# Retuned step tables for the PE side uses, token-slot scatters and next-batch layernorm in a software-pipelined attention and MoE kernel

A Trainium2 kernel in raw Bass, reviewed for correctness before it was run.

## The reference

~~~python
import numpy as np
import jax
import jax.numpy as jnp
def _softmax(x, axis=-1):
    return jax.nn.softmax(x, axis=axis)
def _gelu(x):
    return jax.nn.gelu(x, approximate=True)
def _silu(x):
    return jax.nn.silu(x)
def _sigmoid(x):
    return jax.nn.sigmoid(x)
def _layernorm(x, axis=-1, eps=1e-05):
    m = jnp.mean(x, axis=axis, keepdims=True)
    v = jnp.var(x, axis=axis, keepdims=True)
    return (x - m) / jnp.sqrt(v + eps)
def _scatter_add(tgt, idx, src, axis=0):
    return tgt.at[idx].add(src)
def _segment_sum(src, seg, n):
    return jax.ops.segment_sum(src, seg, n)
kernel_name = 'mk_flamingo_gated_d1_seqx_r4_e9f7d0'
def setup_inputs(seed: int=0):
    np.random.seed(seed)
    _w = jnp.asarray
    def _rec_inputs():
        import jax
        import jax.numpy as jnp
        _rk = jax.random.key(seed)
        x = -0.0002928 + 1 * jax.random.normal(jax.random.fold_in(_rk, 1), (4, 512, 256), jnp.float32)
        _lenS = 512 - jax.random.randint(jax.random.fold_in(_rk, 7), (4,), 0, max(1, 512 // 4) + 1, jnp.int32)
        _lenS2 = 512 - jax.random.randint(jax.random.fold_in(_rk, 8), (4,), 0, max(1, 512 // 4) + 1, jnp.int32)
        _ctx_1024P = jax.random.normal(jax.random.fold_in(_rk, 11), (4, 16, 256), jnp.float32)
        _ctx_1024c = jax.random.dirichlet(jax.random.fold_in(_rk, 511), 0.3 * jnp.ones((16,), jnp.float32), (4, 512))
        _ctx_1024t = jnp.einsum('bsk,bkd->bsd', _ctx_1024c, _ctx_1024P)
        _ctx_1024t = _ctx_1024t * jax.lax.rsqrt(jnp.mean(jnp.square(_ctx_1024t)) + 1e-12) * 0.953939
        ctx_1024 = -1.39393e-06 + 0.999914 * (_ctx_1024t + 0.3 * jax.random.normal(jax.random.fold_in(_rk, 611), (4, 512, 256), jnp.float32))
        _validS = jnp.arange(512)[None, :] < _lenS[:, None]
        _validS2 = jnp.arange(512)[None, :] < _lenS2[:, None]
        _causal = jnp.tril(jnp.ones((512, 512), dtype=bool))
        mask_Bx1xSxS2_ik1 = jnp.where(jnp.broadcast_to(_validS2[:, None, None, :], (4, 1, 512, 512)), 1, 0).astype(jnp.int32)
        _g = jax.random.normal(jax.random.fold_in(_rk, 9001), (2, 1), jnp.float32)
        _g = jnp.sign(_g) * jnp.maximum(jnp.abs(_g), 1.0) + (_g == 0) * 1.0
        g_xattn = _g[0]
        g_ffn = _g[1]
        return (x, ctx_1024, mask_Bx1xSxS2_ik1, g_xattn, g_ffn)
    x, ctx_1024, mask_Bx1xSxS2_ik1, g_xattn, g_ffn = _rec_inputs()
    def _L0_xattn_setup():
        import jax, jax.numpy as jnp
        import numpy as np
        B, S, E, H = (2, 512, 256, 16)
        D = E // H
        key = jax.random.key(seed)
        ks = jax.random.split(key, 14)
        inp = {'query': jax.random.normal(ks[0], (B, S, E), jnp.float32), 'key': jax.random.normal(ks[1], (B, S, E), jnp.float32), 'value': jax.random.normal(ks[2], (B, S, E), jnp.float32), 'adj': jax.random.normal(ks[3], (S, S), jnp.float32), 'mask': jax.random.randint(ks[4], (B, 1, S, S), 0, 2, jnp.int32)}
        sc = 1.0 / np.sqrt(E)
        inp['Wq'] = jax.random.normal(ks[5], (E, E), jnp.float32) * sc
        inp['bq'] = jax.random.normal(ks[6], (E,), jnp.float32) * sc
        inp['Wk'] = jax.random.normal(ks[7], (E, E), jnp.float32) * sc
        inp['bk'] = jax.random.normal(ks[8], (E,), jnp.float32) * sc
        inp['Wv'] = jax.random.normal(ks[9], (E, E), jnp.float32) * sc
        inp['bv'] = jax.random.normal(ks[10], (E,), jnp.float32) * sc
        inp['Wo'] = jax.random.normal(ks[11], (E, E), jnp.float32) * sc
        inp['bo'] = jax.random.normal(ks[12], (E,), jnp.float32) * sc
        return inp
    _L0_xattn_all = _L0_xattn_setup()
    _L0_xattn_in = {k: v for k, v in _L0_xattn_all.items() if k in ('adj', 'Wq', 'bq', 'Wk', 'bk', 'Wv', 'bv', 'Wo', 'bo')}
    del _L0_xattn_all
    def _L0_ffn_setup():
        import jax, jax.numpy as jnp
        import numpy as np
        B, S, H, E, DFF = (4, 1024, 256, 8, 1024)
        key = jax.random.key(seed)
        k0, k1, k2, k3 = jax.random.split(key, 4)
        hidden_states = jax.random.normal(k0, (B, S, H), dtype=jnp.float32)
        gate_w = jax.random.normal(k1, (E, H), dtype=jnp.float32) * 0.02
        w1 = jax.random.normal(k2, (E, H, DFF), dtype=jnp.float32) * 0.02
        b1 = jnp.zeros((E, DFF), dtype=jnp.float32)
        w2 = jax.random.normal(k3, (E, DFF, H), dtype=jnp.float32) * 0.02
        b2 = jnp.zeros((E, H), dtype=jnp.float32)
        return {'hidden_states': hidden_states, 'gate_w': gate_w, 'w1': w1, 'b1': b1, 'w2': w2, 'b2': b2}
    _L0_ffn_all = _L0_ffn_setup()
    _L0_ffn_in = {k: v for k, v in _L0_ffn_all.items() if k in ('gate_w', 'w1', 'b1', 'w2', 'b2')}
    del _L0_ffn_all
    return {'x': x, 'ctx_1024': ctx_1024, 'mask_Bx1xSxS2_ik1': mask_Bx1xSxS2_ik1, 'g_xattn': g_xattn, 'g_ffn': g_ffn, 'L0_xattn_adj': _L0_xattn_in['adj'], 'L0_xattn_Wq': _L0_xattn_in['Wq'], 'L0_xattn_bq': _L0_xattn_in['bq'], 'L0_xattn_Wk': _L0_xattn_in['Wk'], 'L0_xattn_bk': _L0_xattn_in['bk'], 'L0_xattn_Wv': _L0_xattn_in['Wv'], 'L0_xattn_bv': _L0_xattn_in['bv'], 'L0_xattn_Wo': _L0_xattn_in['Wo'], 'L0_xattn_bo': _L0_xattn_in['bo'], 'L0_ffn_gate_w': _L0_ffn_in['gate_w'], 'L0_ffn_w1': _L0_ffn_in['w1'], 'L0_ffn_b1': _L0_ffn_in['b1'], 'L0_ffn_w2': _L0_ffn_in['w2'], 'L0_ffn_b2': _L0_ffn_in['b2']}
def reference(x, ctx_1024, mask_Bx1xSxS2_ik1, g_xattn, g_ffn, L0_xattn_adj, L0_xattn_Wq, L0_xattn_bq, L0_xattn_Wk, L0_xattn_bk, L0_xattn_Wv, L0_xattn_bv, L0_xattn_Wo, L0_xattn_bo, L0_ffn_gate_w, L0_ffn_w1, L0_ffn_b1, L0_ffn_w2, L0_ffn_b2):
    import jax
    import jax.numpy as jnp
    def _L0_xattn_ref(query, key, value, adj, mask, Wq, bq, Wk, bk, Wv, bv, Wo, bo):
        import jax, jax.numpy as jnp
        import numpy as np
        B, S, E, H = (2, 512, 256, 16)
        D = E // H
        b, s, _ = query.shape
        def heads(x, W, bias):
            y = jnp.einsum('bse,ef->bsf', x, W.T) + bias
            return y.reshape(b, s, H, D).transpose(0, 2, 1, 3)
        Q = heads(query, Wq, bq)
        K = heads(key, Wk, bk)
        V = heads(value, Wv, bv)
        scores = jnp.einsum('bhqd,bhkd->bhqk', Q, K) / jnp.sqrt(jnp.float32(D))
        scores = scores + adj[None, None, :, :]
        scores = jnp.where(mask == 0, jnp.float32(-jnp.inf), scores)
        weights = jax.nn.softmax(scores, axis=-1)
        out = jnp.einsum('bhqk,bhkd->bhqd', weights, V)
        out = out.transpose(0, 2, 1, 3).reshape(b, s, E)
        return jnp.einsum('bse,ef->bsf', out, Wo.T) + bo
    def _L0_ffn_ref(hidden_states, gate_w, w1, b1, w2, b2):
        import jax, jax.numpy as jnp
        import numpy as np
        B, S, H, E, DFF = (4, 1024, 256, 8, 1024)
        b, s, h = hidden_states.shape
        x = hidden_states.reshape(-1, h)
        gate_logits = x @ gate_w.T
        gate_probs = jax.nn.softmax(gate_logits, axis=-1)
        expert_idx = jnp.argmax(gate_probs, axis=-1)
        expert_w = jnp.take_along_axis(gate_probs, expert_idx[:, None], axis=1)[:, 0]
        out = jnp.zeros_like(x)
        n_experts = w1.shape[0]
        for e in range(n_experts):
            ye = jax.nn.relu(x @ w1[e] + b1[e]) @ w2[e] + b2[e]
            sel = (expert_idx == e)[:, None]
            out = out + jnp.where(sel, ye * expert_w[:, None], 0.0)
        return out.reshape(b, s, h)
    x = x + jnp.tanh(g_xattn[0]) * _L0_xattn_ref(_layernorm(x, axis=-1), ctx_1024, ctx_1024, L0_xattn_adj, mask_Bx1xSxS2_ik1, L0_xattn_Wq, L0_xattn_bq, L0_xattn_Wk, L0_xattn_bk, L0_xattn_Wv, L0_xattn_bv, L0_xattn_Wo, L0_xattn_bo)
    x = x + jnp.tanh(g_ffn[0]) * _L0_ffn_ref(_layernorm(x, axis=-1), L0_ffn_gate_w, L0_ffn_w1, L0_ffn_b1, L0_ffn_w2, L0_ffn_b2)
    return x
_drawn_inputs = setup_inputs
def setup_inputs(seed=0):
    import zlib
    import numpy as np
    out = dict(_drawn_inputs(seed))
    spreads = {'L0_ffn_b1': (0.0, 0.8), 'L0_ffn_b2': (0.0, 0.445)}
    factors = {'L0_xattn_bq': 5.13, 'L0_xattn_bk': 8.0}
    for name, (base, spread) in spreads.items():
        noise = np.random.default_rng([zlib.crc32(name.encode()), seed]).standard_normal(out[name].shape)
        drawn = base * np.exp(spread * noise) if base else spread * noise
        out[name] = jnp.asarray(drawn.astype(out[name].dtype))
    for name, factor in factors.items():
        out[name] = (out[name] * factor).astype(out[name].dtype)
    return out
~~~

## The kernel before

This version passed the check below.

Parts that the change does not touch are left out, as marked.

~~~python
from contextlib import ExitStack
import concourse.bass as bass
from concourse import mybir
ALU = mybir.AluOpType
ACT = mybir.ActivationFunctionType
AX = mybir.AxisListType
F32 = mybir.dt.float32
BF16 = mybir.dt.bfloat16
I32 = mybir.dt.int32
ds = bass.ds
P = 128
EPS = 1e-5
SHUT = 1e28
BIG = 3e38
K_PARTS = (3, 3, 2)
PAIRS = sum(K_PARTS)
def build(nc, x, ctx_in, mask, g_xattn, g_ffn, adj, Wq, bq, Wk, bk, Wv, bv, Wo, bo,
          gate_w, w1, b1, w2, b2, out):
    B, S, E = x.shape
    X, _, DFF = w1.shape
    D = P // PAIRS
    H = E // D
    QT = S // P
    EC = E // P
    FC = DFF // P
    TOK = B * S
    NT = TOK // P
    SLOTS = NT + X - 1
    SLOTS_R = SLOTS + SLOTS % 2
    KNOWN = TOK - TOK // B
    EARLY = -(-(KNOWN - X * (P - 1)) // P)
    LATE = SLOTS - EARLY
    LATE_R = SLOTS_R - EARLY
    EROWS = 3
    EOUT = 4
    assert LATE % 2 == 0
    HG = 4
    NG = H // HG
    QH = 2
    GROUPS = QH * NG
    QPG = QT // QH
    TPG = QPG * HG
    TILES = GROUPS * TPG
    HALF = S // QH
    VW = 32
    HALF_ORDER = (0, 2, 1, 3)
    NQ = P // (HG * D)
    assert (D, H, E, S, NQ) == (16, 16, 256, 512, 2)
    NB = 6
    NS = 3
    NTB = 2
    LT = 4
    LE = 4
    LP = LE + 1
    LO = LP + QT
    LAG = LO + 1
    FIRST_ACT = (5, 3, 0, 0)
    ACT_SHIFTS = (3, 6)
    def act_shifts(n):
        return n // 8 * len(ACT_SHIFTS) + sum(1 for i in range(n % 8) if i in ACT_SHIFTS)
    def pool_shifts(n):
        return n - act_shifts(n)
    def before(n, bufs):
        t = n % TILES
        if t >= bufs:
            return n - bufs
        if n < TILES:
            return None
        return n - t - 1 - (TILES - 1 - t) % bufs
    PRO = ["Wq", "Wk", "small", "next x", "next x", "next ctx", "next ctx", "next q", "next k", "next q", "next k",
           "Wv", "Wo", "gate"]
    PRE = len(PRO)
    FIRST_NEXT = PRO.index("next x")
    NEXT = 8
    TAIL_A = [(15, "heads", 0), (18, "heads", 1), (23, "turn", 0), (25, "turn", 1), (29, "out", 0),
              (33, "out", 1), (38, "normed", 0), (41, "normed", 1), (43, "gate", (0, 1)), (51, "rank", 0)]
    USES = sorted([(10, "values", 0), (11, "values", 1)] + TAIL_A
                  + [(12, "next x", 0), (14, "next x", 1), (17, "next ctx", 0), (19, "next ctx", 1),
                     (21, "next q", 0), (26, "next k", 0), (30, "next q", 1), (35, "next k", 1)]
                  + [(45, "heads", 2), (46, "heads", 3), (50, "turn", 2), (52, "turn", 3), (53, "out", 2),
                     (56, "out", 3), (61, "normed", 2), (63, "gate", (2,)), (64, "normed", 3),
                     (66, "gate", (3,))], key=lambda use: use[0])
    LAST_USES = sorted([(10, "values", 0), (11, "values", 1), (13, "heads", 0), (14, "heads", 1), (16, "turn", 0),
                        (18, "turn", 1), (20, "out", 0), (22, "out", 1), (27, "normed", 0), (29, "normed", 1),
                        (31, "gate", (0, 1)), (39, "rank", 0), (45, "heads", 2), (46, "heads", 3), (48, "turn", 2),
                        (50, "turn", 3), (52, "out", 2), (54, "out", 3), (59, "normed", 2), (61, "gate", (2,)),
                        (62, "normed", 3), (64, "gate", (3,))], key=lambda use: use[0])
    NEXT_USES = [(k, w, a) for k, w, a in USES if w.startswith("next")]
    ACT_AT, VE_AT, ACT_QK_AT, VE_QK_AT = 1, 1, 2, 3
    OUT_STATS_AT = VE_AT + 1
    OUT_RSTD = ({32: 0, 36: 1, 56: 2, 59: 3}, {23: 0, 25: 1, 55: 2, 57: 3})
    ROW_STEPS = ({36: 0, 39: 1, 59: 2, 63: 3}, {25: 0, 27: 1, 57: 2, 59: 3})
    SHIFT_STEP, EXP_STEP, PICK_STEPS = (45, 33), (46, 34), ((47, 48, 49), (35, 36, 37))
    STATS_STEPS, RSTD_STEP, NORM_STEPS = (61, 62, 64, 65), 66, (67, 69, 71, 73)
    CAST_STEPS = {n + VE_QK_AT + 1: (i, w, a) for i, (n, w, a) in enumerate(USES)
                  if w in ("next q", "next k")}
    SPLIT_STEPS = {n + 1: use for n, use in CAST_STEPS.items()}
    SLOT_STEPS, SCATTERED_STEP = ((53, 55, 57, 59), (41, 43, 45, 47)), (72, 60)
    TABLE_STEPS = (41, 42, 43, 44, 45, 48, 49, 50, 51, 52, 57, 58)
    INDEX_STEP, NORMED_STEPS = TILES - 5, (TILES - 5, TILES - 2)
    ABS_STEPS = {29: 0, 34: 1, 40: 2, 45: 3}
    SHUT_STEPS = {31: 0, 36: 1, 44: 2, 48: 3}
    FIRST_ABS_STEPS, FIRST_SHUT_STEPS = {1: 2, 4: 3}, {2: 2, 5: 3}
    MASK_STEPS, LATE_MASK_STEPS = {42: 0, 44: 1}, {13: 2, 15: 3}
    WV_STEP, WO_STEP, GATE_STEP, FIRST_NORM_STEPS = 3, 6, 8, (2, 3, 4, 5)
    assert min(USES)[0] >= LAG and max(USES)[0] + 3 < LAG + TILES
    PER = len(USES)
    LAST_SHIFT = len(LAST_USES) - PER
    assert PER % 2 == 0 and len(NEXT_USES) == NEXT
    def at_step(uses, n):
        return [(i, w, a) for i, (k, w, a) in enumerate(uses) if k == n]
    def ready(b, i):
        return b * PER + (PRE + i + 1)
    def free(b, i):
        return b * (PER // 2) + (PRE + i) // 2
    def first_next(j):
        return FIRST_NEXT + j - PRE
    def setup_at(what):
        return PRO.index(what) - PRE
    with ExitStack() as st:
        def sb(name, shape, dt=F32):
            return st.enter_context(nc.sbuf_tensor(name, shape, dt))
        def sem(name):
            return st.enter_context(nc.semaphore(name))
        w2s = sb("w2s", [P, X, FC, E])
        stack = w2s[:].rearrange("p x c e -> p (x c e)").bitcast(BF16).rearrange(
            "p (b t h s) -> p b t h s", b=2, t=2, h=H)
        pt = sb("pt", [P, 2, QT, HG, HALF])
        pt_flat = pt[:].rearrange("p a c j q -> p (a c j q)")
        wraw = pt_flat[:, QT * HG * HALF:QT * HG * HALF + 4 * EC * E].rearrange("p (w m e) -> p w m e", w=4, m=EC)
        w1s = pt_flat.rearrange("p (u k f) -> p u k f", u=4, k=EC)
        prob = sb("prob", [P, NB, S])
        negmax = sb("negmax", [P, NB])
        vals = sb("vals", [P, QT, H, VW])
        o_sb = sb("o_sb", [P, NG, QH, HALF])
        adjm = sb("adjm", [P, QT, S])
        adjr = sb("adjr", [P, QT, S])
        shut = sb("shut", [P, 1])
        maski = sb("maski", [P, QT, S], I32)
        xcin = sb("xcin", [P, 2, QT, E])
        xin, cin = xcin[:, 0], xcin[:, 1]
        xT = sb("xT", [P, EC, S])
        cT = sb("cT", [P, EC, S])
        parts = sb("parts", [P, 2, 3, EC, S], BF16)
        rest = sb("rest", [P, S])
        wT = sb("wT", [P, 4, EC, E])
        minus_half = sb("minus_half", [P, QT])
        ident = sb("ident", [P, P])
        stats = sb("stats", [P, QT, 6])
        mv = sb("mv", [P, QT, 2])
        rstd = sb("rstd", [P, QT])
        early = prob[:].rearrange("p n s -> p (n s)")
        rowsm = early[0:X * FC, 3 * E:3 * E + P]
        rowsq = early[0:2 * EC, 4 * E:4 * E + P]
        rowsp = early[0:2 * EC, 4 * E + P:5 * E].rearrange("c (g d h) -> c g d h", g=NQ, d=D)
        colsm = sb("colsm", [P, X * FC + 4])
        gateT = sb("gateT", [P, EC, X])
        bvb = sb("bvb", [P, E])
        bob = sb("bob", [P, E])
        gr = sb("gr", [P, 2])
        tg = sb("tg", [P, 2])
        logit = sb("logit", [P, QT, X])
        b1c = colsm[:, 0:X * FC]
        bqc = colsm[:, X * FC:X * FC + EC]
        bkc = colsm[:, X * FC + EC:X * FC + 2 * EC]
        rows = sb("rows", [P, 2, 2 * E])
        xres = sb("xres", [P, 2, E])
        attn = sb("attn", [P, 2, E])
        atT = sb("atT", [P, 2, EC, P])
        x2T = sb("x2T", [P, 2, EC, P])
        zrow = atT[0:1, 0].rearrange("p c q -> p (c q)")
        gate_r = attn[0:X, 0]
        b2b = maski[:].rearrange("p t s -> p (t s)").bitcast(F32).rearrange("p (x e) -> p x e", x=X)
        hT = adjm[:].rearrange("p t s -> p (t s)").rearrange("p (u c t) -> p u c t", u=2, c=FC)
        xgT = xT[:].rearrange("p k (u t) -> p u k t", u=4)[:, 0:2]
        orow = cT[:, 0].rearrange("p (u e) -> p u e", u=2)
        eout = cT[:].rearrange("p k s -> p (k s)").rearrange("p (u e) -> p u e", u=EOUT)
        spare = parts[:].rearrange("p t a m s -> p (t a m s)").bitcast(F32)
        ew1 = [adjr[:].rearrange("p t s -> p (t s)").rearrange("p (k f) -> p k f", k=EC),
               spare[:, 0:EC * DFF].rearrange("p (k f) -> p k f", k=EC),
               xcin[:].rearrange("p w t e -> p (w t e)").rearrange("p (k f) -> p k f", k=EC), w1s[:, 3]]
        erow = [(spare[:, EC * DFF + 2 * E * u:EC * DFF + 2 * E * u + E],
                 spare[:, EC * DFF + 2 * E * u + E:EC * DFF + 2 * E * (u + 1)]) for u in range(2)]
        erow.append((xT[:, 0, S - E:S], xT[:, 1, S - E:S]))
        ytmp = cT[:, 1].rearrange("p (u e) -> p u e", u=2)
        rinv = sb("rinv", [P, 2, H])
        st2 = sb("st2", [P, 2, 6])
        mv2 = sb("mv2", [P, 2, 2])
        rstd2 = sb("rstd2", [P, 2])
        ids = sb("ids", [P, B + 1, QT], I32)
        pair = sb("pair", [P, QT, 2], I32)
        posi = sb("posi", [P, QT], I32)
        empty = sb("empty", [P, TOK * X // P, 2], I32)
        slots = sb("slots", [P, SLOTS_R, 2], I32)
        eid = sb("eid", [P, SLOTS_R], I32)
        base_i = sb("base_i", [P, SLOTS_R], I32)
        gidx = sb("gidx", [P, 2], I32)
        eidx = sb("eidx", [P, EARLY], I32)
        least, done, stepd = (sb(n, [P, X]) for n in ("least", "done", "stepd"))
        xidx = sb("xidx", [P, 2], I32)
        sidx = sb("sidx", [P, 2], I32)
        ltri = sb("ltri", [P, P], BF16)
        ones = sb("ones", [P, P], BF16)
        onehot = sb("onehot", [P, QT, X], BF16)
        seven = sb("seven", [P, X])
        region = sb("region", [P, X])
        region0 = sb("region0", [P, X])
        thr = sb("thr", [P, NT])
        slotn = sb("slotn", [P, SLOTS_R])
        live = sb("live", [P, B + 1])
        dead = sb("dead", [P, B + 1])
        iot = sb("iot", [P, SLOTS_R], I32)
        key, place = (sb(n, [P, QT, X]) for n in ("key", "place"))
        mx, sm, em, km, wt, posf = (sb(n, [P, QT]) for n in ("mx", "sm", "em", "km", "wt", "posf"))
        cnt, tiles, end, end2, span = (sb(n, [P, X]) for n in ("cnt", "tiles", "end", "end2", "span"))
        cmp_t = sb("cmp_t", [P, X, NT])
        cmp_s = sb("cmp_s", [P, SLOTS_R, X])
        ef, bf = sb("ef", [P, SLOTS_R]), sb("bf", [P, SLOTS_R])
        bank = [st.enter_context(nc.psum_tensor(f"bank{i}", [P, 512], F32)) for i in range(8)]
        sc_bank, tr_bank, pv_bank, sp_bank = bank[0:NS], bank[NS:NS + NTB], bank[5], bank[6:8]
        x1_d = nc.dram_tensor("x1_d", [TOK + 1, E], F32, kind="Internal").ap()
        xn_d = nc.dram_tensor("xn_d", [TOK + 1, E], F32, kind="Internal").ap()
        slot_d = nc.dram_tensor("slot_d", [X * TOK + P, 2], I32, kind="Internal").ap()
        x_v = x.rearrange("b (t p) e -> b p t e", p=P)
        c_v = ctx_in.rearrange("b (t p) e -> b p t e", p=P)
        m_v = mask.rearrange("b o (t p) s -> b p (o t) s", p=P)
        adj_v = adj.rearrange("(t p) s -> p t s", p=P)
        xt_v = x.rearrange("b (t p) e -> (b t) p e", p=P)
        out_v = out.rearrange("b s e -> (b s) e")
        w1_v = w1.rearrange("x (k p) f -> x p k f", p=P)
        (s_small, s_gatew, s_bcast, s_x, s_ctx, s_mask, s_const, s_m, s_stat, s_mv, s_rstd,
         s_xn, s_p0, s_rest, s_p1, s_parts, s_stack, s_adjm, s_penal, s_v, s_score,
         s_xT, s_masked, s_shact, s_shpool, s_trans, s_cact, s_abs, s_pv, s_osb, s_tg, s_vinit) = [
            sem(n) for n in (
                "small", "gatew", "bcast", "x", "ctx", "mask", "const", "m", "stat", "mv",
                "rstd", "xn", "p0", "rest", "p1", "parts", "stack", "adjm", "penal", "v",
                "score", "xT", "masked", "shact", "shpool", "trans", "cact", "abs", "pv", "osb", "tg", "vinit")]
        s_wraw = [sem(f"wraw{w}") for w in range(4)]
        s_waited = [sem("waited0"), sem("waited1")]
        t_x, t_out = ([sem(f"{n}{k}") for k in range(2)] for n in ("t_xres", "t_out"))
        s_adj, s_perm, s_issued = sem("adj"), sem("perm"), sem("issued")
        s_first = [sem(f"first{g}") for g in range(NG)]
        r_fill, f_free = sem("r_fill"), sem("f_free")
        s_eps, t_eps, s_half = sem("eps"), sem("t_eps"), sem("half")
        s_md = [sem("md0"), sem("md1")]
        (t_rinv, t_attn, t_atT, t_x1, t_stat, t_mv, t_rstd, t_row, t_x2T, t_rowfree, r_dve, t_ones) = [
            sem("t_" + n) for n in (
                "rinv", "attn", "atT", "x1", "stat", "mv", "rstd", "row", "x2T", "rowfree", "r_dve", "ones")]
        (r_exp, r_sub, r_oh, r_pair, r_scat, r_free, r_ids, r_init, r_eid, r_w2,
         r_b2, r_mx, r_st, r_wt) = [sem("r_" + n) for n in (
             "exp", "sub", "oh", "pair", "scat", "free", "ids", "init", "eid",
             "w2", "b2", "mx", "st", "wt")]
        r_slots = [sem("r_slots0"), sem("r_slots1")]
        (f_xt, f_xgT, f_h, f_hT, f_y, f_tmp, f_out, f_gi, f_xi, f_si) = [
            sem("f_" + n) for n in ("xt", "xgT", "h", "hT", "y", "tmp", "out", "gi", "xi", "si")]
        e_dve, e_eid, e_slots, e_idx = (sem("e_" + n) for n in ("dve", "eid", "slots", "idx"))
        e_w1 = [sem(f"e_w1{u}") for u in range(len(ew1))]
        e_row, e_x1 = ([sem(f"e_{n}{u}") for u in range(EROWS)] for n in ("row", "x1"))
        e_sc = [sem(f"e_sc{u}") for u in range(EOUT)]
        f_w1 = [sem("f_w1_0"), sem("f_w1_1")]
        f_row = [sem("f_row0"), sem("f_row1")]
        f_x1 = [sem("f_x1_0"), sem("f_x1_1")]
        f_sc = [sem("f_sc0"), sem("f_sc1")]
        def xg_bank(u):
            return bank[0][:, u * E:(u + 1) * E]
        def h_bank(u, c):
            return bank[1 + 2 * u + c // 4][:, (c % 4) * P:(c % 4 + 1) * P]
        def y_bank(u):
            return bank[5 + u][:, 0:E]
        def early_y_bank(s):
            return y_bank(0 if s == 1 else s % 2)
        block = st.enter_context(nc.Block(no_gpsimd_drain=True))
        def wait_apart(eng, s, value):
            eng.wait_ge(s, value)
            eng.sem_inc(s_waited[eng is nc.vector], 1)
        FIRST = 16 * 2 * PAIRS
        STACKED = NQ * FIRST
        def place_of(h):
            m, near = divmod(h, H // EC)
            return near * EC + m
        def stack_in(eng, par, t, g, m0, m1, ranks, done):
            pairs = [(q, k) for q, n in enumerate(K_PARTS) for k in range(n)]
            for rank in ranks:
                a = pairs[rank][t]
                eng.dma_start(
                    stack[rank:P:PAIRS, par, t, g * HG * EC:(g + 1) * HG * EC].rearrange(
                        "p o (h m) s -> p (o h) m s", m=EC)[:, :, m0:m1].rearrange("p h m s -> p h (m s)"),
                    parts[g * (P // NQ):(g + 1) * (P // NQ), t, a, m0:m1].rearrange("p m s -> p (m s)")).then_inc(done, 16)
        def heads_of(g):
            return g % NG if g < NG else HALF_ORDER[g % NG]
        def tile_of(n):
            g, r = divmod(n % TILES, TPG)
            qh, hg = g // NG, heads_of(g)
            q2, j = divmod(r, HG)
            return g, qh * QPG + q2, q2, hg * HG + j, j
        @block.sync
        def _(sp):
            def load_w(n):
# ... lines 299 to 440 left out
        def _(po):
# ... lines 442 to 544 left out
            def step(b, n, last=False):
# ... lines 546 to 550 left out
                if n in OUT_RSTD[last]:
                    tail_rstd(b, OUT_RSTD[last][n])
                if n == SLOT_STEPS[last][0]:
                    pairs(b)
                if n in SLOT_STEPS[last]:
                    to_slots(SLOT_STEPS[last].index(n))
                if n == SCATTERED_STEP[last]:
                    slots_written(b)
                if n in LATE_MASK_STEPS:
# ... lines 560 to 562 left out
                if last:
# ... lines 564 to 567 left out
                    return
                if n == RSTD_STEP and b + 2 < B:
                    norm(b + 2)
                if n in CAST_STEPS:
# ... lines 572 to 650 left out
        def _(pe):
# ... lines 652 to 718 left out
            def tail_use(b, i, what, k):
                if what == "rank":
                    pe.wait_ge(r_oh, b + 1)
                    o = bank_free(b, i)
# ... lines 723 to 732 left out
                    return
                if what == "gate":
                    pe.wait_ge(t_x2T, b * 4 + k[-1] + 1)
                    o = bank_free(b, i)
# ... lines 737 to 742 left out
                u = k % 2
                if what == "heads":
                    o = bank_free(b, i)
                    for a in range(NG):
                        mm = pe.transpose(o[:, a * P:(a + 1) * P], o_sb[:, a, int(k < 2), u * P:(u + 1) * P],
                                          ident[:])
                if what == "turn":
                    pe.wait_ge(t_attn, b * 4 + k + 1)
                    o = bank_free(b, i)
                    for c in range(EC):
                        mm = pe.transpose(o[:, c * P:(c + 1) * P], attn[:, u, c * P:(c + 1) * P], ident[:])
                if what == "out":
                    pe.wait_ge(t_atT, b * 4 + k + 1)
                    o = bank_free(b, i)
                    for c in range(EC):
                        mm = pe.matmul(o[:, 0:E], atT[:, u, c], wT[:, 3, c], start=c == 0, stop=c == EC - 1)
                if what == "normed":
                    pe.wait_ge(t_row, b * 4 + k + 1)
                    o = bank_free(b, i)
# ... lines 762 to 795 left out
            def step(b, n, uses, last=False):
# ... lines 797 to 813 left out
                for i, what, k in at_step(uses, n):
                    if what == "heads" and k == 2:
                        pe.wait_ge(s_osb, b * GROUPS + (NG + 2))
                    if what == "values":
# ... lines 818 to 831 left out
            for n in range(LAG):
# ... lines 833 to 839 left out
                if n == GATE_STEP:
                    pe.wait_ge(s_gatew, 16)
                    o = bank_free(0, setup_at("gate"))
                    for k in range(EC):
                        mm = pe.transpose(o[:, k * X:(k + 1) * X], gate_r[:, k * P:(k + 1) * P], ident[0:X, 0:X])
# ... lines 845 to 877 left out
            def last_tail(what, k=0):
                i = next(i for i, (n, w, a) in enumerate(TAIL_A) if w == what and (what == "gate" or a == k))
                tail_use(B, i + LAST_SHIFT, what, TAIL_A[i][2])
            for n in range(LAG, TILES + LT):
                step(B - 1, n, LAST_USES, True)
# ... lines 883 to 888 left out
            pe.wait_ge(s_osb, B * GROUPS + 2)
            last_tail("heads", 0)
            last_tail("heads", 1)
            early_hidden(0, 1)
            early_turn(1)
            last_tail("turn", 0)
            last_tail("turn", 1)
            early_hidden(1, 0)
            last_tail("out", 0)
# ... lines 898 to 901 left out
            early_turn(2)
            last_tail("normed", 0)
            last_tail("normed", 1)
            early_hidden(2, 0)
            last_tail("gate")
            early_hidden(2, 1)
            early_y(1, 0)
            last_tail("rank")
            early_y(1, 1)
            for s in range(2, EARLY):
# ... lines 912 to 952 left out
        def _(act):
# ... lines 954 to 990 left out
            def tail_use(b, i, what, k):
                if what not in ("turn", "normed"):
                    return
                act.wait_ge(s_m, ready(b, i))
                dst, done = (atT, t_atT) if what == "turn" else (x2T, t_x2T)
                act.activation(dst[:, k % 2], sp_bank[i % 2][:, 0:E].rearrange("p (k q) -> p k q", k=EC),
                               ACT.Copy).then_inc(done, 1)
# ... lines 998 to 1057 left out
            for n in range(LAG):
# ... lines 1059 to 1067 left out
                if n == GATE_STEP:
                    gate = setup_at("gate")
                    act.wait_ge(s_m, ready(0, gate))
                    act.activation(gateT[:].rearrange("p k x -> p (k x)"), sp_bank[gate % 2][:, 0:EC * X],
                                   ACT.Copy).then_inc(s_md[gate % 2], 1)
                    act.wait_ge(s_bcast, 64)
                    act.activation(tg[:], gr[:], ACT.Tanh).then_inc(s_tg, 1)
# ... lines 1075 to 1088 left out
            def last_tail(what, k):
                i = next(i for i, (n, w, a) in enumerate(TAIL_A) if w == what and a == k)
                tail_use(B, i + LAST_SHIFT, what, k)
            for n in range(LAG, TILES + LE):
# ... lines 1093 to 1101 left out
            turned_rows(1, 1)
            last_tail("turn", 0)
            last_tail("turn", 1)
            e = expert_of(1)
            hidden(1, 1, e, 0)
            hidden(1, 1, e, 1)
            turned_rows(2, 0)
            last_tail("normed", 0)
            last_tail("normed", 1)
            e = expert_of(2)
            hidden(2, 0, e, 0)
# ... lines 1113 to 1136 left out
        def _(ve):
# ... lines 1138 to 1167 left out
            def tail_use(b, i, what, k):
                o = sp_bank[i % 2]
                if what == "heads":
                    u = k % 2
                    o4 = o[:].rearrange("p (h w) -> p h w", w=VW)
# ... lines 1173 to 1180 left out
                if what == "out":
# ... lines 1182 to 1188 left out
                    ve.scalar_tensor_tensor(out=r[:, 0:E], in0=r[:, 0:E], scalar=tg[:, 0:1], in1=xres[:, u],
                                            op0=ALU.mult, op1=ALU.add).then_inc(t_x1, 1)
                if what == "gate":
                    ve.wait_ge(s_m, ready(b, i))
                    t = (k[0] + 2) % 4
                    ve.tensor_copy(logit[:, t:t + len(k), :].rearrange("p t x -> p (t x)"),
                                   o[:, 0:len(k) * X]).then_inc(s_md[i % 2], 1)
                if what == "rank":
                    ve.wait_ge(s_m, ready(b, i))
                    place_tokens(b, i, o)
# ... lines 1199 to 1214 left out
            ROUTE_LINKS = 9
# ... lines 1216 to 1226 left out
            def route_tops(b):
# ... lines 1228 to 1230 left out
                link(ve.tensor_reduce(em[:], logit[:], AX.X, ALU.max), b)
                link(ve.tensor_tensor(key[:], logit[:], per_tile(em[:]), ALU.is_equal), b)
            def route_first(b):
                link(ve.tensor_tensor(key[:], key[:], per_expert(seven[:]), ALU.mult), b)
                link(ve.tensor_reduce(km[:], key[:], AX.X, ALU.max), b)
                ve.scalar_tensor_tensor(out=onehot[:], in0=key[:], scalar=live[:, ds(b, 1)], in1=per_tile(km[:]),
                                        op0=ALU.mult, op1=ALU.is_equal).then_inc(r_oh, 1)
            def route_weight(b):
# ... lines 1239 to 1292 left out
            def early_span():
                early(ve.tensor_scalar(stepd[:], stepd[:], float(P), float(TOK), ALU.mult, ALU.add))
            gate_i = next(i for i, (n, w, k) in enumerate(USES) if w == "gate")
            last_gate_i = next(i for i, (n, w, k) in enumerate(LAST_USES) if w == "gate")
            def step(b, n, uses, last=False):
                if n < TILES or not last:
# ... lines 1299 to 1353 left out
                if not last and b + 2 < B:
                    if n in STATS_STEPS:
                        norm_stats(b + 2, STATS_STEPS.index(n))
                    if n in NORM_STEPS:
                        norm(b + 2, NORM_STEPS.index(n))
            for t in range(QT):
                norm_stats(0, t)
# ... lines 1361 to 1409 left out
            def last_tail(what, k=0):
                i = next(i for i, (n, w, a) in enumerate(TAIL_A) if w == what and (what == "gate" or a == k))
                tail_use(B, i + LAST_SHIFT, what, TAIL_A[i][2])
                return i + LAST_SHIFT
            ve.wait_ge(r_b2, 16)
            last_tail("heads", 0)
            last_tail("heads", 1)
            for k in range(2):
                last_tail("out", k)
# ... lines 1419 to 1421 left out
            early_out(0)
            last_gate = last_tail("gate")
            route_shift(B, last_gate)
            route_tops(B)
            route_first(B)
            route_weight(B)
            last_rank = last_tail("rank")
            early_out(1)
            linked = (B + 1) * ROUTE_LINKS
# ... lines 1431 to 1478 left out
_INS = ["x", "ctx_1024", "mask_Bx1xSxS2_ik1", "g_xattn", "g_ffn", "L0_xattn_adj", "L0_xattn_Wq",
        "L0_xattn_bq", "L0_xattn_Wk", "L0_xattn_bk", "L0_xattn_Wv", "L0_xattn_bv", "L0_xattn_Wo",
        "L0_xattn_bo", "L0_ffn_gate_w", "L0_ffn_w1", "L0_ffn_b1", "L0_ffn_w2", "L0_ffn_b2"]
def kernel(**inputs):
# ... lines 1483 to 1487 left out
    for name in _INS:
        a = np.ascontiguousarray(inputs[name])
        arrays[f"in_{name}"] = a
        args.append(nc.dram_tensor(f"in_{name}", a.shape, mybir.dt.from_np(a.dtype), kind="ExternalInput").ap())
    shape = inputs["x"].shape
    out = nc.dram_tensor("out_y", shape, F32, kind="ExternalOutput").ap()
# ... lines 1494 to 1497 left out
~~~

## The change

The kernel runs attention as a 64-tile software pipeline and fits the tail work (head turns, output projection, layernorm, gating, slot scatter, next batch's Q and K) into fixed steps of that pipeline. The change moves several of these side jobs by one to eight steps so that they interfere less with the score, transpose and PV streams. `turn 1`, `next k 0`, two of the three gate uses, the slot scatters, the rstd step and the four normalisation steps for batch b+2 all shift. The arithmetic, the buffers and the semaphores stay as they were.

~~~diff
--- before.py
+++ after.py
@@ -71,16 +71,16 @@
            "Wv", "Wo", "gate"]
     PRE = len(PRO)
     FIRST_NEXT = PRO.index("next x")
     NEXT = 8
-    TAIL_A = [(15, "heads", 0), (18, "heads", 1), (23, "turn", 0), (25, "turn", 1), (29, "out", 0),
-              (33, "out", 1), (38, "normed", 0), (41, "normed", 1), (43, "gate", (0, 1)), (51, "rank", 0)]
+    TAIL_A = [(15, "heads", 0), (18, "heads", 1), (23, "turn", 0), (26, "turn", 1), (29, "out", 0),
+              (33, "out", 1), (38, "normed", 0), (41, "normed", 1), (44, "gate", (0, 1)), (51, "rank", 0)]
     USES = sorted([(10, "values", 0), (11, "values", 1)] + TAIL_A
                   + [(12, "next x", 0), (14, "next x", 1), (17, "next ctx", 0), (19, "next ctx", 1),
-                     (21, "next q", 0), (26, "next k", 0), (30, "next q", 1), (35, "next k", 1)]
+                     (21, "next q", 0), (27, "next k", 0), (30, "next q", 1), (35, "next k", 1)]
                   + [(45, "heads", 2), (46, "heads", 3), (50, "turn", 2), (52, "turn", 3), (53, "out", 2),
                      (56, "out", 3), (61, "normed", 2), (63, "gate", (2,)), (64, "normed", 3),
-                     (66, "gate", (3,))], key=lambda use: use[0])
+                     (68, "gate", (3,))], key=lambda use: use[0])
     LAST_USES = sorted([(10, "values", 0), (11, "values", 1), (13, "heads", 0), (14, "heads", 1), (16, "turn", 0),
                         (18, "turn", 1), (20, "out", 0), (22, "out", 1), (27, "normed", 0), (29, "normed", 1),
                         (31, "gate", (0, 1)), (39, "rank", 0), (45, "heads", 2), (46, "heads", 3), (48, "turn", 2),
                         (50, "turn", 3), (52, "out", 2), (54, "out", 3), (59, "normed", 2), (61, "gate", (2,)),
@@ -90,13 +90,13 @@
     OUT_STATS_AT = VE_AT + 1
     OUT_RSTD = ({32: 0, 36: 1, 56: 2, 59: 3}, {23: 0, 25: 1, 55: 2, 57: 3})
     ROW_STEPS = ({36: 0, 39: 1, 59: 2, 63: 3}, {25: 0, 27: 1, 57: 2, 59: 3})
     SHIFT_STEP, EXP_STEP, PICK_STEPS = (45, 33), (46, 34), ((47, 48, 49), (35, 36, 37))
-    STATS_STEPS, RSTD_STEP, NORM_STEPS = (61, 62, 64, 65), 66, (67, 69, 71, 73)
+    STATS_STEPS, RSTD_STEP, NORM_STEPS = (61, 62, 64, 65), 67, (69, 70, 72, 74)
     CAST_STEPS = {n + VE_QK_AT + 1: (i, w, a) for i, (n, w, a) in enumerate(USES)
                   if w in ("next q", "next k")}
     SPLIT_STEPS = {n + 1: use for n, use in CAST_STEPS.items()}
-    SLOT_STEPS, SCATTERED_STEP = ((53, 55, 57, 59), (41, 43, 45, 47)), (72, 60)
+    SLOT_STEPS, SCATTERED_STEP = ((54, 59, 62, 67), (41, 43, 46, 47)), (73, 60)
     TABLE_STEPS = (41, 42, 43, 44, 45, 48, 49, 50, 51, 52, 57, 58)
     INDEX_STEP, NORMED_STEPS = TILES - 5, (TILES - 5, TILES - 2)
     ABS_STEPS = {29: 0, 34: 1, 40: 2, 45: 3}
     SHUT_STEPS = {31: 0, 36: 1, 44: 2, 48: 3}
~~~

## The check

The check is the build for the chip, then a run in the instruction-level simulator with its race detector on. The run must end, and the outputs must be finite and agree with the reference within bounds. The ways it can end:

A. it passes
B. a data race: two accesses to the same memory (SBUF, PSUM or DRAM) that nothing orders, a PSUM bank conflict among them
C. a semaphore race: a wait that different increments can meet, or an increment or clear that is not ordered with a wait and can change what the wait sees
D. deadlock or hang: instructions wait on each other for ever, whether the build finds the cycle, the simulator stops, or the run times out
E. NaN or inf turns up in an output or on the way
F. wrong values: finite, but they differ from the reference by more than the check allows
G. a read of memory that was never written or still holds another tile's data, or an access out of bounds
H. the build refuses the kernel: no space, an operand or instruction that the hardware rules do not allow, or a check of the builder such as low-precision accumulation
I. the chip stops the program with an error

## The review, before the run

**Geometry.** `QT=4`, `HG=4`, `NG=4` and `QH=2` give `GROUPS=8`, `TPG=8` and `TILES=64`. `LP=5` and `LO=9`, so `LAG=10`. A prologue `for n in range(LAG)` covers steps 0–9. One steady batch must then advance exactly 64 tiles, since `tile_of` uses `n % TILES`. Its steps are therefore 10–73. The assertion `max(USES)[0] + 3 < LAG + TILES` states the same limit: work placed up to three steps after a use must stay below 74.

**Use order and side banks.** Sorting the new `USES` gives the same 30 entries in the same order. `turn 1` at 26 stays index 10, `next k 0` at 27 stays 11, gate (0,1) at 44 stays 18, and gate (3) at 68 stays 29. `PER` stays 30, so `ready`, `free`, bank parity and `LAST_SHIFT` are unchanged. The latest use gives 68 + 3 = 71 < 74.

**Bank reuse.** `next k 0` (index 11, bank 1) is now drained by VectorE at 27 + `VE_QK_AT` = 30. `next q 1` (index 13, bank 1) is issued by PE at step 30. This was one step apart before. The visible PE `step` places its use loop at the end, after the omitted lines that should hold scores, transposes and PV. VectorE's step 30 should therefore not need anything behind PE's wait. The tie costs time but forms no evident cycle. The gate at 44 drains at 45, before index 20 at 46. The other same-bank pairs keep their gap.

**Split chain.** `CAST_STEPS` become 25, 31, 34, 39 and `SPLIT_STEPS` 26, 32, 35, 40. The keys are distinct. The single `rest` buffer is consumed at 31–32 before `next q 1` reaches VectorE at 33.

**Routing.** Gate (0,1) now reaches `logit` at VectorE step 45, which is also `SHIFT_STEP[0]`. Previously it was step 44. This is safe only if uses precede the route code inside the VectorE step, and that part is not shown. The reverse order would make VectorE wait on its own later copy. Gate (3) lands at 69, after the picks at 47–49 and before the next batch's shift.

**Slots.** `pairs(b)` moves to 54, still after the rank drain near 52. The four scatters run at 54, 59, 62 and 67, and `slots_written` at 73, the last valid step. For the last batch, 41, 43, 46, 47 precede 60. All `to_slots` calls are still emitted.

**Layernorm of batch b+2, the least trusted place.** `STATS_STEPS` end at 65 and the GpSimd rstd is at 67, before the first normalisation at 69, so that order is sound. However, `NORM_STEPS` is now (69, 70, 72, 74). VectorE emits tile t only through `if n in NORM_STEPS: norm(b + 2, NORM_STEPS.index(n))`. The old table ended at 73, exactly the final step. Step 74 lies outside 10–73, and the next batch restarts at step 10, so `norm(b + 2, 3)` appears never to be emitted for b = 0 or b = 1.

With one completion per tile on `s_xn`, batches 0 and 1 give 8 and batch 2 adds only 3, a total of 11. In batch 1 at step 12, `next x` transposes batch 2's four normalised tiles, so its wait should need 12. The normalisations that could supply the missing count belong to batch 3 and sit at steps 69–72 of that same batch 1. VectorE cannot get there while PE is stopped and no scores arrive. PE, VectorE and then the remaining engines stop.

If the consumer did not wait for the fourth tile, it would transpose raw `x` and give wrong values instead. A per-tile or full-count wait is much the likelier form. The omitted VectorE loop bounds are the one thing that could clear this. They would have to run a step past what the assertion and the period imply.

**Other hazards.** No shapes, dtypes, addresses or arithmetic change. Build legality, PSUM write rules and uninitialised reads are as in the passing version.

Chances: A 0.24, B 0.03, C 0.02, D 0.63, E 0.01, F 0.04, G 0.01, H 0.01, I 0.01.

Forecast: D

## The result

The version deadlocked.

~~~text
DeadlockException: Deadlock detected!
simulate(): machine quiescent with 7 timeline(s) still parked — deadlock:
  core 0 I-1045: parked on SemWait { wait: SyncWait { sync_type: semaphore, id: 122, ant_name: Some("masked"), wait_mode: sem_ge_imm, wait_value: Some(78), wait_reg: None }, receive_overhead_ns: 8 }
  core 0 I-213: parked on SemWait { wait: SyncWait { sync_type: semaphore, id: 117, ant_name: Some("adjm"), wait_mode: sem_ge_imm, wait_value: Some(8), wait_reg: None }, receive_overhead_ns: 0 }
  core 0 I-3038: parked on SemWait { wait: SyncWait { sync_type: semaphore, id: 111, ant_name: Some("xn"), wait_mode: sem_ge_imm, wait_value: Some(12), wait_reg: None }, receive_overhead_ns: 12 }
  core 0 I-6764: parked on SemWait { wait: SyncWait { sync_type: semaphore, id: 125, ant_name: Some("trans"), wait_mode: sem_ge_imm, wait_value: Some(74), wait_reg: None }, receive_overhead_ns: 8 }
  core 0 I-6766: parked on DeviceAcquire { device: Engine { engine: Activation, component: WAIT_STAGE }, role: OTHER, parts: DeviceParts { mask: 65535, mode: 0 } }
  core 0 I-6768: parked on DeviceAcquire { device: Engine { engine: Activation, component: WAIT_STAGE }, role: OTHER, parts: DeviceParts { mask: 65535, mode: 0 } }
  core 0 I-8862: parked on SemWait { wait: SyncWait { sync_type: semaphore, id: 120, ant_name: Some("score"), wait_mode: sem_ge_imm, wait_value: Some(78), wait_reg: None }, receive_overhead_ns: 11 }
  Core 0: DVE waits for PE, PE waits for DVE.
  The program has branches, so an instruction said to be still to come may never run.
  Core 0: DVE is stuck at I-8862 (EventSemaphore, just before kernel.py:1306): score (Sem120) is 77 and must be >= 78. PE I-3044 (Matmult, kernel.py:773) would add 1, but comes 5 instructions after I-3038, where PE is stuck; 178 more instructions would add to it.
  Core 0: PE is stuck at I-3038 (EventSemaphore, just before kernel.py:682): xn (Sem111) is 11 and must be >= 12. DVE I-9236 (TensorScalarPtr, kernel.py:1145) would add 1, but comes 254 instructions after I-8862, where DVE is stuck; 2 more instructions would add to it.
  Core 0: SP is stuck at I-213 (DMACopy, kernel.py:362): adjm (Sem117) is 6 and must be >= 8. PL I-1051 (TensorTensor, kernel.py:493) would add 1, but comes 4 instructions after I-1045, where PL is stuck; 9 more instructions would add to it.
  Core 0: PL is stuck at I-1045 (EventSemaphore, just before kernel.py:549): masked (Sem122) is 77 and must be >= 78. DVE I-10690 (ISA, kernel.py:1306) would add 1, but comes 2 instructions after I-8862, where DVE is stuck; 178 more instructions would add to it.
[cut]
~~~

## The repair

A later version passed the same check. Against the failing version:

~~~diff
--- before.py
+++ after.py
@@ -85,19 +85,19 @@
                         (31, "gate", (0, 1)), (39, "rank", 0), (45, "heads", 2), (46, "heads", 3), (48, "turn", 2),
                         (50, "turn", 3), (52, "out", 2), (54, "out", 3), (59, "normed", 2), (61, "gate", (2,)),
                         (62, "normed", 3), (64, "gate", (3,))], key=lambda use: use[0])
     NEXT_USES = [(k, w, a) for k, w, a in USES if w.startswith("next")]
     ACT_AT, VE_AT, ACT_QK_AT, VE_QK_AT = 1, 1, 2, 3
     OUT_STATS_AT = VE_AT + 1
     OUT_RSTD = ({32: 0, 36: 1, 56: 2, 59: 3}, {23: 0, 25: 1, 55: 2, 57: 3})
     ROW_STEPS = ({36: 0, 39: 1, 59: 2, 63: 3}, {25: 0, 27: 1, 57: 2, 59: 3})
     SHIFT_STEP, EXP_STEP, PICK_STEPS = (45, 33), (46, 34), ((47, 48, 49), (35, 36, 37))
-    STATS_STEPS, RSTD_STEP, NORM_STEPS = (61, 62, 64, 65), 67, (69, 70, 72, 74)
+    STATS_STEPS, RSTD_STEP, NORM_STEPS = (61, 62, 64, 65), 67, (69, 70, 72, 73)
     CAST_STEPS = {n + VE_QK_AT + 1: (i, w, a) for i, (n, w, a) in enumerate(USES)
                   if w in ("next q", "next k")}
     SPLIT_STEPS = {n + 1: use for n, use in CAST_STEPS.items()}
     SLOT_STEPS, SCATTERED_STEP = ((54, 59, 62, 67), (41, 43, 46, 47)), (73, 60)
     TABLE_STEPS = (41, 42, 43, 44, 45, 48, 49, 50, 51, 52, 57, 58)
     INDEX_STEP, NORMED_STEPS = TILES - 5, (TILES - 5, TILES - 2)
     ABS_STEPS = {29: 0, 34: 1, 40: 2, 45: 3}
     SHUT_STEPS = {31: 0, 36: 1, 44: 2, 48: 3}
     FIRST_ABS_STEPS, FIRST_SHUT_STEPS = {1: 2, 4: 3}, {2: 2, 5: 3}
~~~

## Why

**The fault.** The new table is `NORM_STEPS = ... (69, 70, 72, 74)`. VectorE emits a normalisation of batch b+2 only when its step number is in that table: `if n in NORM_STEPS:` then `norm(b + 2, NORM_STEPS.index(n))`. One batch covers 64 steps and starts at `LAG`, which is 10, so the last step is 73. Step 74 never comes, and tile 3 of batch b+2 is not normalised for b = 0 or b = 1. The loop header is left out above, but the counts in the message agree with this.

**The counts.**
- `xn` stands at 11, which is 4 + 4 for batches 0 and 1 plus 3 for batch 2.
- The tool says I-9236 would add 1 and 2 more instructions would add to it, so the whole VectorE program can reach only 11 + 3 = 14. Four batches of four tiles need 16. The two missing increments are the fourth tiles of batches 2 and 3.
- `score` stands at 77, and 1 + 178 increments remain. That makes 256, which is four batches of 64 tiles at one increment each. So 77 is the 64 tiles of batch 0 plus tiles 0 to 12 of batch 1.
- In `USES`, `(12, "next x", 0)` follows. In batch 1 it handles batch 2's rows, which need 3 × 4 = 12. This matches the wait for 12 at which PE is parked.

**The order of waits.**
- On PE, the wait I-3038 for `xn` ≥ 12 stands before the matmul I-3044, which would give the 78th `score`.
- On VectorE, the wait I-8862 for `score` ≥ 78 stands before I-9236, the next instruction that would raise `xn`. By the count, I-9236 is the first of batch 3's three normalisations.
- So PE waits for VectorE's I-9236, and VectorE cannot reach it until PE passes I-3038.

The rest follows from this. GpSimd waits for `masked` ≥ 78, which VectorE would raise. SP waits for `adjm` ≥ 8, which GpSimd would raise. An ordinary wait for `trans` ≥ 74 is also parked, with two Activation instructions held at the wait stage. The printed text does not say who would raise `trans`.

The increment from I-9236 would in any case have belonged to another batch. Had it been reachable, the count of 12 would not have meant that batch 2's tile 3 was normalised.

**The repair.** One number changes: 74 becomes 73. That is the last step of the loop, and the old passing table also ended there. `norm(b + 2, 3)` is emitted again, `xn` can reach 12 before the next batch's step 12, and the tile is really normalised. This is a cure and does not merely silence the check, because the missing work is restored and the version passed the same check, outputs included.

**Not involved.** The other moves stay in the repaired version and pass: `turn 1` at 26, `next k 0` at 27, the gates at 44 and 68, `RSTD_STEP` at 67, the first three normalisation steps, `SLOT_STEPS`, and `SCATTERED_STEP` at 73.

**Not settled.** The lines around kernel.py:682 and 1145 and the headers of the steady loops are left out above, so their reading as the `next x` wait and the normalisation rests on the counts. What a version without the wait would have computed is not run.

## On a chip

Yes. PE would stop at its wait for `xn` ≥ 12 and VectorE at its wait for `score` ≥ 78, and the run would end as a hang, because the increment for batch 2's fourth tile is absent from the VectorE program and the next one stands behind VectorE's own wait. This rests on the code and on "Debugging Trainium Hangs" in the Trainium skill, which lists unsatisfiable semaphore waits among the causes of kernel hangs; a run on a chip is not run.

## The review in hindsight

The review named the right line, cause and letter. The step that decided it was working out the range of steps from `LAG` and `TILES`, then comparing it with the table: "Step 74 lies outside 10–73". It then counted the semaphore: 8 from two batches plus 3, "a total of 11", against a need of 12. The tool printed exactly those two numbers.

It also placed the waiter at batch 1's step 12 and said that the only later increments sit at steps 69–72 of that same batch, behind VectorE's wait for scores. The message shows this cycle.

For this fault, the one thing it said could clear it was the left-out loop bounds. The counts in the message close that doubt. Its clearances of the other moved steps also hold in outcome, since the repair keeps them and passes. One supporting sentence is not exact: "The other same-bank pairs keep their gap" overlooks `turn 1` (index 10) and `out 0` (index 12) on bank 0, whose gap shrinks from four steps to three.

## What to carry to other kernels

When work is dispatched by `if n in TABLE`, check every entry of a retuned table against the steps the loop really runs; an entry past the end drops the work silently. An assertion over one table, here `max(USES)[0] + 3 < LAG + TILES`, says nothing about its neighbours. Then count the increments that the whole program can emit against the largest wait: here 14 were possible where four batches of four tiles call for 16, and the first shortfall, 11 against 12, stopped the machine.
